# A change to a kernel

A Trainium2 kernel in raw Bass. Each change is traced through the code before it is run; then its result is given, and at the end why.

## The inputs

From the reference program:

~~~python
kernel_name = 'mk_seq_preln_d2_jaxref_r4_9c5523'
~~~

The reference program's inputs, by name, type and shape:

~~~text
L0_attn_x: float32 [16, 512, 256]
L0_attn_Wq: float32 [256, 256]
L0_attn_bq: float32 [256]
L0_attn_Wk: float32 [256, 256]
L0_attn_bk: float32 [256]
L0_attn_Wv: float32 [256, 256]
L0_attn_bv: float32 [256]
L0_attn_Wo: float32 [256, 256]
L0_attn_bo: float32 [256]
L0_ffn_W_r: float32 [256, 256]
L0_ffn_W_k: float32 [256, 256]
L0_ffn_W_v: float32 [256, 256]
L0_ffn_mu_r: float32 [256]
L0_ffn_mu_k: float32 [256]
L1_attn_q_w: float32 [256, 256]
L1_attn_k_w: float32 [256, 256]
L1_attn_v_w: float32 [256, 256]
L1_attn_o_w: float32 [256, 256]
L1_ffn_wf: float32 [256, 256]
L1_ffn_uf: float32 [256, 256]
L1_ffn_bf: float32 [256]
L1_ffn_wi: float32 [256, 256]
L1_ffn_ui: float32 [256, 256]
L1_ffn_bi: float32 [256]
L1_ffn_wc: float32 [256, 256]
L1_ffn_uc: float32 [256, 256]
L1_ffn_bc: float32 [256]
L1_ffn_wo: float32 [256, 256]
L1_ffn_uo: float32 [256, 256]
L1_ffn_bo: float32 [256]
L1_ffn_in_c: float32 [256]
~~~

## The kernel

This version passes the check below.

~~~python
import concourse.bass as bass
from concourse import mybir
from contextlib import ExitStack
TERM = 16
Q_TERMS = (0, 1, 2, 0, 1, 0)
K_TERMS = (0, 0, 0, 1, 1, 2)
ROW_EXTRA = 6 * TERM
ROWS_ALIBI = 6
ROW_MAX = ROW_EXTRA + ROWS_ALIBI
ROWS = ROW_MAX + 2
W_NAMES = ("q0", "k0", "v0", "o0", "fr", "fk", "fv", "q1", "k1", "v1", "o1",
           "wf", "uf", "wi", "ui", "wc", "uc", "wo", "uo")
COL_NAMES = ("bq", "bk", "mu_r", "mu_k", "bf", "bi", "bc", "in_c")
ROW_NAMES = ("bv", "bo", "bo_rnn")
BEATS = 32
HALF_MAX = 20
LOOP_START = 2
B_TOTAL = 16
DENSE_BANKS = 3
LAST_BUFFERS = 4
def _steps():
    table = [[[] for _ in range(BEATS)] for _ in (0, 1)]
    def put(slot, beat, kind, layer, off, index=0):
        table[slot][beat].append((kind, layer, off, index))
    for slot in (0, 1):
        e_layer, e_off, m_layer, m_off = SLOTS[slot]
        p_layer, p_off, pm_layer, pm_off = SLOTS[1 - slot]
        before = 0 if slot else -1
        put(slot, 2, "back", p_layer, p_off + before, 3)
        for g in range(3):
            put(slot, 8 * g + 11, "back", e_layer, e_off, g)
        put(slot, 0, "maxT", pm_layer, pm_off + before, 1)
        put(slot, HALF_MAX, "maxT", m_layer, m_off, 0)
    put(0, 2, "norm1", 0, 1)
    put(0, 3, "unit1", 0, 1)
    for k in (0, 1):
        put(0, k, "v", 1, -1, k)
        put(0, 3 + k, "onT", 1, -2, k)
        put(0, 5 + k, "proj", 1, -2, k)
        put(0, 6 + k, "nT1", 0, 1, k)
        put(0, 10 + k, "nT4", 1, -2, k)
        put(0, 25 + 2 * k, "zo", 1, -2, k)
    put(0, 6, "norm4", 1, -2)
    put(0, 7, "unit4", 1, -2)
    for k, beat in enumerate((8, 9, 17, 18)):
        put(0, beat, "qk", 0, 1, k)
        put(0, beat + 2, "mid", 0, 1, k)
    for k, beat in enumerate((11, 13, 15, 19, 21, 23)):
        put(0, beat, "gates", 1, -2, k)
        put(0, beat + 1, "gates_end", 1, -2, k)
    put(0, 24, "recur", 1, -2)
    for k in (0, 1):
        put(1, 3 + k, "onT", 0, 0, k)
        put(1, 5 + k, "proj", 0, 0, k)
        put(1, 9 + 12 * k, "v", 0, 1, k)
        put(1, 10 + k, "nT2", 0, 0, k)
        put(1, 14 + k, "fk", 0, 0, k)
        put(1, 16 + k, "fr", 0, 0, k)
        put(1, 18 + k, "fv", 0, 0, k)
        put(1, 23 + k, "nT3", 0, 0, k)
    put(1, 6, "norm2", 0, 0)
    put(1, 7, "unit2", 0, 0)
    put(1, 11, "mix", 0, 0)
    put(1, 19, "norm3", 0, 0)
    put(1, 20, "unit3", 0, 0)
    for k in range(4):
        put(1, 25 + k, "qk", 1, 0, k)
        put(1, 27 + k, "mid", 1, 0, k)
    return table
SLOTS = ((0, 0, 1, -1), (1, -1, 0, 1))
BANKED = ("v", "onT", "proj", "nT1", "nT2", "nT3", "nT4", "gates", "zo", "qk", "fk", "fr", "fv", "back", "maxT")
STEPS = _steps()
ORDER = [s for slot in STEPS for beat in slot for s in beat if s[0] in BANKED]
PLACE = {s: n for n, s in enumerate(ORDER)}
assert len(PLACE) == len(ORDER)
IN_TURN = -(-len(ORDER) // DENSE_BANKS) * DENSE_BANKS
ORDER += [None] * (IN_TURN - len(ORDER))
OTHER_EXP = (-2, 1)
OTHER_MAX = (-2, 1)
MAX_START = (5, 0)
def max_units(slot, beat):
    start = MAX_START[slot]
    edge = lambda t: max(0, t - start) * 32 // (BEATS - start)
    units = range(edge(beat), edge(beat + 1))
    return units[:len(units) - len(units) // 2], units[len(units) - len(units) // 2:]
PER_SEQ = dict(x_in=16, res_in=16, bias_added=1, x2_stored=16, x2_in=16, x3_stored=16, zo_stored=16,
               shifted_a=4, shifted=4, square=2, ffn_out=2, keep=1, new=1, state=1)
for _n in "1234":
    PER_SEQ.update({"stats" + _n: 4, "moments" + _n: 4, "eps" + _n: 1, "rstd" + _n: 1, "normed" + _n: 4,
                    f"nT{_n}_full": 2, f"nT{_n}_out": 2})
for _l in "01":
    PER_SEQ.update({k + _l: n for k, n in dict(
        v_full=2, v_out=2, onT_full=2, onT_out=2, proj_full=2, proj_out=2, qk_full=4, qk_high=4, qk_out=4,
        qk_mid=4, qk_low=4, back_full=4, recip=4, back_out=4, maxT_full=2, maxT_out=2, max_high=2, max_low=2,
        av_full=16, av_out=4,
        q_stored=16, k_stored=16, stack_lo=144, stack_hi=144, rows_lo=32, rows_hi=32).items()})
for _l in "01":
    for _b in "ab":
        PER_SEQ.update({k + _b + _l: 32 for k in ("max_full", "max_out", "score_full", "exp_out")})
PER_SEQ.update(gates_full1=6, gates_out1=6, zo_full1=2, zo_out1=2, fk_full0=2, fk_out0=2, fr_full0=2, fr_out0=2,
               fv_full0=2, fv_out0=2)
def freed_by(step):
    kind, layer, _, index = step
    name = kind + "_out" if kind[0] == "n" else f"{kind}_out{layer}"
    return name, index + 1
def sequence_stack_kernel(nc, x, weights, columns, rows, ident_f, ident_b, causal, extra_q, extra_k, out):
    fp32, bf16 = mybir.dt.float32, mybir.dt.bfloat16
    ALU, ACT = mybir.AluOpType, mybir.ActivationFunctionType
    AX_X = mybir.AxisListType.X
    B, S, D = x.shape
    assert B == B_TOTAL
    H, HD = 16, 16
    V_HEAD = HD + 1
    V_ROW = V_HEAD * (H - 1) + 32
    NT = S // 128
    NC = D // 128
    EPS = 1e-5
    SCALE = float(HD) ** -0.5
    parts_dram = [[nc.dram_tensor(f"parts_{n}{layer}", (3, NC * 128, S), bf16, kind="Internal").ap() for n in "qk"]
                  for layer in (0, 1)]
    x2_dram = nc.dram_tensor("x_after_layer0", (B, S, D), fp32, kind="Internal").ap()
    x3_dram = nc.dram_tensor("x_after_attention1", (B, S, D), fp32, kind="Internal").ap()
    zo_dram = nc.dram_tensor("output_gate_input", (B, S, D), fp32, kind="Internal").ap()
    ctx = ExitStack()
    with ctx:
        def sb(name, shape, dt=fp32):
            return ctx.enter_context(nc.sbuf_tensor(name, shape, dt))
        W = sb("W", [128, len(W_NAMES), NC, D])
        col = sb("col", [128, len(COL_NAMES), NC])
        half = sb("half", [128, 2, NC])
        one_minus = sb("one_minus", [128, 2, NC])
        row = sb("row", [128, len(ROW_NAMES), D])
        idf = sb("idf", [128, 128])
        idb = sb("idb", [128, 128], bf16)
        msk = sb("msk", [128, 128], bf16)
        zero_col = sb("zero_col", [128, 1])
        x_sb = sb("x_sb", [128, NT, D])
        xres = [sb("xres0", [128, NT, D]), sb("xres1", [128, NT, D])]
        stat = sb("stat", [128, NT, 6])
        mom = sb("mom", [128, NT, 2])
        var_eps = sb("var_eps", [128, NT])
        minus_half = sb("minus_half", [128, NT])
        rstd = sb("rstd", [128, NT])
        eps = sb("eps", [128, NT])
        credit_cell = sb("credit_cell", [128, 2 + LAST_BUFFERS])
        wait_cell = sb("wait_cell", [128, 2])
        h_sb = sb("h_sb", [128, NT, D])
        on = [sb("on0", [128, NT, D]), sb("on1", [128, NT, D])]
        hT = sb("hT", [128, NC, S + 1])
        hN = sb("hN", [128, NC, S])
        rest = sb("rest", [128, 2, S])
        parts = sb("parts", [128, 2, 3, NC, S], bf16)
        Qs = [sb(f"Qs{n}", [128, H, S], bf16) for n in (0, 1)]
        Ks = [sb(f"Ks{n}", [128, H, S], bf16) for n in (0, 1)]
        V = [sb(f"V{n}", [128, NT, V_ROW]) for n in (0, 1)]
        mx = [sb(f"mx{n}", [128, 2, NT, 8]) for n in (0, 1)]
        mparts = sb("mparts", [128, NT, 2, 8], bf16)
        mT = sb("mT", [16, S], bf16)
        P = sb("P", [128, 2, 4, S])
        oT = sb("oT", [128, S])
        rcp = sb("rcp", [128, NT, 4])
        mix = sb("mix", [128, 2, NC, S])
        act2 = sb("act2", [128, NC, S])
        gate_r = sb("gate_r", [128, NT, D])
        c2 = sb("c2", [128, NC, S])
        SC = ctx.enter_context(nc.psum_tensor("SC", [128, 2, S], fp32))
        MX = ctx.enter_context(nc.psum_tensor("MX", [128, 2, S], fp32))
        AV = ctx.enter_context(nc.psum_tensor("AV", [128, S], fp32))
        DN = ctx.enter_context(nc.psum_tensor("DN", [128, DENSE_BANKS, S], fp32))
        sem = {n: ctx.enter_context(nc.semaphore(n)) for n in PER_SEQ}
        for n in ("consts_in", "memsets", "halves", "state_set", "cu_full", "cu_out",
                  "zsum", "ztanh", "zfinal",
                  *(f"z_{n}{p}" for n in ("in", "stored") for p in range(LAST_BUFFERS))):
            sem[n] = ctx.enter_context(nc.semaphore(n))
        def w(name):
            return W[:, W_NAMES.index(name), :, :]
        def c_(name, c):
            i = COL_NAMES.index(name)
            return col[:, i, c:c + 1]
        credited = ("state", "x3_stored", *(f"z_stored{p}" for p in range(LAST_BUFFERS)))
        class Turn:
            def __init__(self, eng):
                self.eng, self.n, self.i = eng, {}, None
            def done(self, ins, name, by=1):
                self.n[name] = self.n.get(name, 0) + by
                ins.then_inc(sem[name], by)
            def need(self, name, off, n):
                value = self.i * PER_SEQ[name] + (off * PER_SEQ[name] + n + (name in credited))
                if isinstance(value, int):
                    value = min(value, B * PER_SEQ[name] + (name in credited))
                else:
                    assert (LOOP_START + off) * PER_SEQ[name] + n + (name in credited) > 0, name
                if not isinstance(value, int) or value > 0:
                    self.eng.wait_ge(sem[name], value)
            def has(self, off):
                return not isinstance(self.i, int) or 0 <= self.i + off < B
            def steps(self, slot, beat):
                for step in STEPS[slot][beat]:
                    if self.has(step[2]):
                        yield step
            def run(self, body):
                for i in range(-1, LOOP_START):
                    self.i = i
                    body()
                self.n = {}
                with self.eng.Fori(LOOP_START, B - 1) as i:
                    self.i = i
                    body()
                for name, n in self.n.items():
                    assert n == PER_SEQ[name], (name, n, PER_SEQ[name])
                for i in (B - 1, B, B + 1):
                    self.i = i
                    body()
        def bank(step):
            return DN[:, PLACE[step] % DENSE_BANKS, :]
        def heads_of_V(layer, k):
            tiles = V[layer][:, 2 * k:2 * k + 2, 0:V_HEAD * H]
            return tiles.rearrange("p t (h d) -> p t h d", d=V_HEAD)[:, :, :, 0:HD]
        def token_tiles(ap):
            return ap.rearrange("p (t d) -> p t d", d=D)
        def dram(ap, i):
            if isinstance(i, int):
                return ap[i].rearrange("(t p) d -> p t d", p=128)
            return ap[bass.ds(i, 1)].rearrange("o (t p) d -> p (o t) d", p=128)
        def gate_in(p):
            return Ks[0][:].rearrange("p h n -> p (h n)").bitcast(fp32)[:, p * NT * D:(p + 1) * NT * D]
        def x_last(p):
            return Qs[0][:].rearrange("p h n -> p (h n)").bitcast(fp32)[:, p * NT * D:(p + 1) * NT * D]
        block = ctx.enter_context(nc.Block())
        @block.sync
        def _(sp):
            for dst, src in ((W[:], weights.rearrange("w (c p) n -> p w c n", p=128)),
                             (col[:], columns),
                             (idf[:], ident_f), (idb[:], ident_b), (msk[:], causal),
                             (Qs[0][ROW_EXTRA:ROWS], extra_q[0]), (Qs[1][ROW_EXTRA:ROWS], extra_q[1]),
                             (Ks[0][ROW_EXTRA:ROWS], extra_k), (Ks[1][ROW_EXTRA:ROWS], extra_k)):
                sp.dma_start(dst, src).then_inc(sem["consts_in"], 16)
            for r in range(len(ROW_NAMES)):
                sp.dma_start(row[:, r, :], rows[r:r + 1, :].partition_broadcast(128)).then_inc(sem["consts_in"], 16)
            t = Turn(sp)
            where = {}
            def at(off):
                return where[off]
            def store_parts(layer, off, sides=(0, 1)):
                for side in sides:
                    t.need(f"qk_low{layer}", off, 2 * side + 2)
                    t.done(sp.dma_start(parts_dram[layer][side].rearrange("t (c p) n -> p t c n", p=128),
                                        parts[:, side]), "qk"[side] + f"_stored{layer}", 16)
            def load_stack(layer, off, hi):
                if hi:
                    for b in "ab":
                        t.need(f"score_full{b}{layer}", off - 1, 32)
                else:
                    t.need(f"q_stored{layer}", off, 16)
                    t.need(f"k_stored{layer}", off, 16)
                heads = slice(8 * hi, 8 * hi + 8)
                for side in (0, 1):
                    src = parts_dram[layer][side]
                    dst = (Qs, Ks)[side][layer]
                    runs = ([(k, p, 1) for k, p in enumerate(K_TERMS)] if side
                            else [(0, 0, 3), (3, 0, 2), (5, 0, 1)])
                    for k, p, m in runs:
                        t.done(sp.dma_start(dst[TERM * k:TERM * (k + m), heads],
                                            src[p:p + m].rearrange("t (d h) n -> (t d) h n", h=H)[:, heads]),
                               ("stack_lo", "stack_hi")[hi] + str(layer), 16)
            def load_max_rows(layer, off, hi):
                t.need(f"maxT_out{layer}", off, hi + 1)
                for part in (0, 1):
                    t.done(sp.dma_start(Qs[layer][ROW_MAX + part:ROW_MAX + part + 1, 8 * hi:8 * hi + 8],
                                        mT[8 * part:8 * part + 8, :]), ("rows_lo", "rows_hi")[hi] + str(layer), 16)
            def slot0():
                if t.has(0):
                    load_max_rows(0, 0, 1)
                if t.has(-1):
                    load_stack(1, -1, 1)
                if t.has(-2):
                    t.need("x3_stored", -3, 16)
                    t.done(sp.dma_start(xres[1][:], dram(x2_dram, at(-2))), "x2_in", 16)
                if t.has(0):
                    t.need("x2_stored", -1, 16)
                    t.done(sp.dma_start(xres[0][:], dram(x, at(0))), "res_in", 16)
                if t.has(1):
                    store_parts(0, 1, (0,))
                if t.has(-1):
                    load_max_rows(1, -1, 0)
                if t.has(-2):
                    t.need("proj_out1", -2, 2)
                    t.done(sp.dma_start(dram(x3_dram, at(-2)), xres[1][:]), "x3_stored", 16)
                if t.has(1):
                    store_parts(0, 1, (1,))
                    load_stack(0, 1, 0)
                if t.has(-2):
                    t.need("zo_out1", -2, 2)
                    t.done(sp.dma_start(dram(zo_dram, at(-2)), gate_r[:]), "zo_stored", 16)
            def slot1():
                if t.has(-1):
                    load_max_rows(1, -1, 1)
                if t.has(1):
                    load_stack(0, 1, 1)
                    load_max_rows(0, 1, 0)
                if t.has(0):
                    t.need("normed3", 0, 4)
                    t.done(sp.dma_start(dram(x2_dram, at(0)), xres[0][:]), "x2_stored", 16)
                    store_parts(1, 0)
                    load_stack(1, 0, 0)
            def turn():
                for off in (-2, 0):
                    where[off] = t.i + off if isinstance(t.i, int) else sp.snap(t.i + off)
                slot0()
                slot1()
            t.run(turn)
            for b in "ab":
                sp.wait_ge(sem[f"score_full{b}0"], 32 * B)
                sp.wait_ge(sem[f"max_full{b}0"], 32 * B)
            sp.wait_ge(sem["x3_stored"], 16 * B + 1)
            sp.wait_ge(sem["zo_stored"], 16 * B)
            with sp.Fori(0, B // LAST_BUFFERS) as i:
                numbers = [sp.snap(LAST_BUFFERS * i + p) for p in range(LAST_BUFFERS)]
                for p, n in enumerate(numbers):
                    sp.wait_ge(sem[f"z_stored{p}"], 16 * i + 1)
                    sp.dma_start(token_tiles(gate_in(p)), dram(zo_dram, n)).then_inc(sem[f"z_in{p}"], 16)
                    sp.dma_start(token_tiles(x_last(p)), dram(x3_dram, n)).then_inc(sem[f"z_in{p}"], 16)
            for p in range(LAST_BUFFERS):
                sp.wait_ge(sem[f"z_stored{p}"], 16 * (B // LAST_BUFFERS) + 1)
        @block.gpsimd
        def _(pool):
            pool.wait_ge(sem["memsets"], N_MEMSETS)
            pool.wait_ge(sem["consts_in"], CONSTS)
            t = Turn(pool)
            def step(kind, layer, off, k):
                if kind[:4] == "norm":
                    n = kind[4]
                    t.need("moments" + n, off, 4)
                    t.done(pool.tensor_tensor(var_eps[:], mom[:, :, 1], eps[:], ALU.add), "eps" + n)
                    t.need("eps" + n, off, 1)
                    t.done(pool.tensor_tensor(rstd[:], var_eps[:], minus_half[:], ALU.pow), "rstd" + n)
                elif kind == "mid":
                    side, c = k // 2, k % 2
                    t.need(f"qk_mid{layer}", off, k + 1)
                    if k == 3:
                        for b in "ab":
                            t.need(f"score_full{b}{layer}", off - 1, 16)
                    t.done(pool.tensor_tensor(parts[:, side, 2, c, :], rest[:, k % 2, :], parts[:, side, 1, c, :],
                                              ALU.subtract), f"qk_low{layer}")
                elif kind == "fk":
                    t.need("fk_out0", off, k + 1)
                    t.done(pool.tensor_tensor(act2[:, k, :], act2[:, k, :], act2[:, k, :], ALU.mult), "square")
            def turn():
                for slot in (0, 1):
                    for beat in range(BEATS):
                        if slot == 0 and beat == 20 and t.has(0):
                            t.need("res_in", 0, 16)
                            for tt in range(NT):
                                ins = pool.tensor_tensor(xres[0][:, tt, :], xres[0][:, tt, :], row[:, 1, :], ALU.add)
                            t.done(ins, "bias_added")
                        for s in t.steps(slot, beat):
                            step(*s)
            t.run(turn)
            pool.wait_ge(sem["cu_out"], 2)
            with pool.Fori(0, B // LAST_BUFFERS) as i:
                for p in range(LAST_BUFFERS):
                    pool.wait_ge(sem[f"z_in{p}"], 32 * i + 32)
                    pool.tensor_tensor(gate_in(p), gate_in(p), h_sb[:].rearrange("p t d -> p (t d)"), ALU.add)\
                        .then_inc(sem["zsum"], 1)
        @block.scalar
        def _(act):
            act.wait_ge(sem["memsets"], N_MEMSETS)
            act.wait_ge(sem["consts_in"], CONSTS)
            act.wait_ge(sem["halves"], N_HALVES)
            t = Turn(act)
            def exp_unit(layer, off, u):
                g, kt, pair = u // 8, u // 2 % 4, u % 2
                if u >= 4 and pair == 0:
                    t.need(f"av_full{layer}", off, u // 2 - 1)
                elif pair == 0:
                    t.need(f"av_full{1 - layer}", off + OTHER_EXP[layer], 15 + u // 2)
                n = queries(layer, kt)
                for a in (0, 1):
                    t.need(f"score_full{'ab'[a]}{layer}", off, u + 1)
                    t.done(act.activation(P[:, kt % 2, 2 * pair + a, 0:n], SC[:, a, 0:n], ACT.Exp, scale=SCALE),
                           f"exp_out{'ab'[a]}{layer}")
            def unload(layer, off, g):
                if g:
                    t.need(f"back_full{layer}", off, g)
                else:
                    t.need(f"back_full{1 - layer}", off + OTHER_EXP[layer], 4)
                t.need(f"av_full{layer}", off, 4 * g + 4)
                t.done(act.activation(oT[:], AV[:], ACT.Copy), f"av_out{layer}")
            def step(kind, layer, off, k):
                o = bank((kind, layer, off, k)) if kind in BANKED else None
                both = slice(2 * k, 2 * k + 2)
                if kind in ("onT", "nT1", "nT2", "nT3", "nT4"):
                    tag = str(layer) if kind == "onT" else ""
                    t.need(kind + "_full" + tag, off, k + 1)
                    dst = hN[:, k, :] if kind in ("nT1", "nT3") else hT[:, k, 1:S + 1]
                    t.done(act.activation(dst, o, ACT.Copy), kind + "_out" + tag)
                    if kind == "nT2":
                        for m in (1, 0):
                            t.done(act.activation(mix[:, m, k, :], o, ACT.Copy, scale=c_(("mu_r", "mu_k")[m], k)),
                                   "shifted_a")
                elif kind == "qk":
                    side, c = k // 2, k % 2
                    t.need(f"qk_full{layer}", off, k + 1)
                    bias = c_(("bq", "bk")[side], c) if layer == 0 else zero_col[:]
                    t.done(act.activation(parts[:, side, 0, c, :], o, ACT.Identity, bias=bias), f"qk_high{layer}")
                elif kind == "maxT":
                    t.need(f"maxT_full{layer}", off, k + 1)
                    t.done(act.activation(mT[:], o[0:16, :].bitcast(bf16)[:, 0:S], ACT.Copy), f"maxT_out{layer}")
                elif kind == "v" and layer == 1:
                    t.need("v_full1", off, k + 1)
                    t.done(act.activation(heads_of_V(1, k), o.rearrange("p (t h d) -> p t h d", t=2, d=HD), ACT.Copy),
                           "v_out1")
                elif kind == "mid":
                    t.need(f"qk_out{layer}", off, k + 1)
                    t.done(act.activation(parts[:, k // 2, 1, k % 2, :], rest[:, k % 2, :], ACT.Copy), f"qk_mid{layer}")
                elif kind == "fr":
                    if k == 0:
                        t.need("zo_stored", off - 2, 16)
                    t.need("fr_full0", off, k + 1)
                    t.done(act.activation(gate_r[:, both, :], token_tiles(o), ACT.Tanh, scale=0.5), "fr_out0")
                elif kind == "gates_end":
                    gate, c = k // 2, k % 2
                    o = bank(("gates", layer, off, k))
                    t.need("gates_full1", off, k + 1)
                    dst, bias, scale = ((mix[:, 0, c, :], half[:, 0, c:c + 1], 0.5),
                                        (mix[:, 1, c, :], half[:, 1, c:c + 1], 0.5),
                                        (act2[:, c, :], c_("bc", c), 1.0))[gate]
                    t.done(act.activation(dst, o, ACT.Tanh, bias=bias, scale=scale), "gates_out1")
                elif kind == "zo":
                    t.need("zo_full1", off, k + 1)
                    t.done(act.activation(gate_r[:, both, :], token_tiles(o), ACT.Copy), "zo_out1")
            def turn():
                for slot in (0, 1):
                    e_layer, e_off, _, _ = SLOTS[slot]
                    p_layer, p_off, _, _ = SLOTS[1 - slot]
                    before = 0 if slot else -1
                    if slot == 0 and t.has(1):
                        t.need("normed1", 0, 4)
                        t.done(act.dma_start(x_sb[:], dram(x, t.i + 1 if isinstance(t.i, int) else act.snap(t.i + 1))),
                               "x_in", 16)
                    for beat in range(BEATS):
                        if t.has(e_off):
                            exp_unit(e_layer, e_off, beat)
                        if beat == 1 and t.has(p_off + before):
                            unload(p_layer, p_off + before, 3)
                        if beat in (9, 17, 25) and t.has(e_off):
                            unload(e_layer, e_off, beat // 8 - 1)
                        for s in t.steps(slot, beat):
                            step(*s)
            t.run(turn)
            with act.Fori(0, B // LAST_BUFFERS) as i:
                numbers = [act.snap(LAST_BUFFERS * i + p) for p in range(LAST_BUFFERS)]
                def store(p):
                    act.wait_ge(sem["zfinal"], LAST_BUFFERS * i + p + 1)
                    act.dma_start(dram(out, numbers[p]), token_tiles(x_last(p))).then_inc(sem[f"z_stored{p}"], 16)
                for p in range(LAST_BUFFERS):
                    act.wait_ge(sem["zsum"], LAST_BUFFERS * i + p + 1)
                    act.activation(gate_in(p), gate_in(p), ACT.Tanh).then_inc(sem["ztanh"], 1)
                    if p:
                        store(p - 1)
                store(LAST_BUFFERS - 1)
        @block.vector
        def _(dve):
            for buf, value in ((hT[:, :, 0:1], 0.0), (zero_col[:], 0.0), (V[0][:], 1.0), (V[1][:], 1.0), (minus_half[:], -0.5), (c2[:], 0.0), (eps[:], EPS)):
                dve.memset(buf, value).then_inc(sem["memsets"], 1)
            for i, n in enumerate(credited[1:]):
                dve.memset(credit_cell[:, i:i + 1], 0.0).then_inc(sem[n], 1)
            dve.wait_ge(sem["memsets"], N_MEMSETS)
            dve.wait_ge(sem["consts_in"], CONSTS)
            i_mu, i_f = COL_NAMES.index("mu_r"), COL_NAMES.index("bf")
            dve.tensor_scalar(one_minus[:], col[:, i_mu:i_mu + 2, :], -1.0, 1.0, ALU.mult, ALU.add).then_inc(sem["halves"], 1)
            dve.tensor_scalar(half[:], col[:, i_f:i_f + 2, :], 0.5, None, ALU.mult).then_inc(sem["halves"], 1)
            for name in ("uf", "ui", "uc", "uo"):
                dve.tensor_scalar(w(name), w(name), 0.5, None, ALU.mult).then_inc(sem["halves"], 1)
            for c in range(NC):
                dve.tensor_scalar(c2[:, c, :], c2[:, c, :], c_("in_c", c), 2.0, ALU.add, ALU.mult).then_inc(sem["halves"], 1)
            dve.wait_ge(sem["halves"], N_HALVES)
            dve.memset(credit_cell[:, 1 + LAST_BUFFERS:2 + LAST_BUFFERS], 0.0).then_inc(sem["state"], 1)
            t = Turn(dve)
            def norm(n, off, src):
                for tt in range(NT):
                    t.done(dve.bn_stats(stat[:, tt, :], src[:, tt, :]), "stats" + n)
                t.need("stats" + n, off, 4)
                dve.memset(wait_cell[:, 1:2], 0.0)
                for tt in range(NT):
                    t.done(dve.bn_aggr(mom[:, tt, :], stat[:, tt, :]), "moments" + n)
            def normed(n, off, src):
                t.need("rstd" + n, off, 1)
                for tt in range(NT):
                    t.done(dve.tensor_scalar(h_sb[:, tt, :], src[:, tt, :], mom[:, tt, 0:1], rstd[:, tt:tt + 1],
                                             ALU.subtract, ALU.mult), "normed" + n)
            def max_unit(layer, off, u):
                pair, qt = u // 4, u % 4
                for a in (0, 1):
                    t.need(f"max_full{'ab'[a]}{layer}", off, u + 1)
                    h = 2 * (pair % 4) + a
                    t.done(dve.reduce_max(mx[layer][:, pair // 4, qt, h:h + 1], MX[:, a, 0:keys(layer, qt)], axis=AX_X),
                           f"max_out{'ab'[a]}{layer}")
            def max_parts(layer, off, hi):
                for b in "ab":
                    t.need(f"max_out{b}{layer}", off, 16 * (hi + 1))
                t.done(dve.tensor_scalar(mparts[:, :, 0, :], mx[layer][:, hi], -1.0, None, ALU.mult), f"max_high{layer}")
                t.need(f"max_high{layer}", off, hi + 1)
                t.done(dve.scalar_tensor_tensor(mparts[:, :, 1, :], mx[layer][:, hi], -1.0, mparts[:, :, 0, :],
                                                ALU.mult, ALU.subtract), f"max_low{layer}")
            def step(kind, layer, off, k):
                o = bank((kind, layer, off, k)) if kind in BANKED else None
                both = slice(2 * k, 2 * k + 2)
                if kind == "v" and layer == 0:
                    t.need("v_full0", off, k + 1)
                    for a in (0, 1):
                        ins = dve.tensor_tensor(heads_of_V(0, k)[:, a],
                                                o[:, a * D:(a + 1) * D].rearrange("p (h d) -> p h d", d=HD),
                                                row[:, 0, :].rearrange("p (h d) -> p h d", d=HD), ALU.add)
                    t.done(ins, "v_out0")
                elif kind == "qk":
                    side, c = k // 2, k % 2
                    t.need(f"qk_high{layer}", off, k + 1)
                    if k >= 2:
                        t.need(f"qk_low{layer}", off, k - 1)
                    bias = c_(("bq", "bk")[side], c) if layer == 0 else zero_col[:]
                    t.done(dve.scalar_tensor_tensor(rest[:, k % 2, :], o, bias, parts[:, side, 0, c, :],
                                                    ALU.add, ALU.subtract), f"qk_out{layer}")
                elif kind == "back":
                    t.need(f"back_full{layer}", off, k + 1)
                    if k:
                        t.need(f"back_out{layer}", off, k)
                    else:
                        t.need(f"back_out{1 - layer}", off + OTHER_EXP[layer], 4)
                    back = o.rearrange("p (t h m) -> p t h m", h=4, m=32)
                    t.done(dve.reciprocal(rcp[:], back[:, :, :, HD]), f"recip{layer}")
                    t.need(f"recip{layer}", off, k + 1)
                    t.done(dve.tensor_tensor(
                        on[layer][:, :, 4 * HD * k:4 * HD * (k + 1)].rearrange("p t (h d) -> p t h d", d=HD),
                        back[:, :, :, 0:HD], rcp[:].unsqueeze(3).to_broadcast([128, NT, 4, HD]), ALU.mult),
                        f"back_out{layer}")
                elif kind == "proj":
                    if k == 0:
                        t.need("x2_in", off, 16) if layer else t.need("bias_added", off, 1)
                    t.need(f"proj_full{layer}", off, k + 1)
                    t.done(dve.tensor_tensor(xres[layer][:, both, :], token_tiles(o), xres[layer][:, both, :], ALU.add),
                           f"proj_out{layer}")
                elif kind == "norm1":
                    t.need("x_in", off, 16)
                    norm("1", off, x_sb)
                elif kind in ("norm2", "norm4"):
                    t.need(f"proj_out{layer}", off, 2)
                    norm(kind[4], off, xres[layer])
                elif kind == "norm3":
                    t.need("ffn_out", off, 2)
                    norm("3", off, xres[0])
                elif kind[:4] == "unit":
                    normed(kind[4], off, x_sb if kind[4] == "1" else xres[layer])
                elif kind == "mix":
                    t.need("nT2_out", off, 2)
                    t.need("shifted_a", off, 4)
                    for n, m in enumerate((1, 0)):
                        for c in range(NC):
                            t.done(dve.scalar_tensor_tensor(mix[:, m, c, :], hT[:, c, 0:S], one_minus[:, m, c:c + 1],
                                                            mix[:, m, c, :], ALU.mult, ALU.add), "shifted")
                elif kind == "fk":
                    t.need("fk_full0", off, k + 1)
                    t.done(dve.tensor_scalar(act2[:, k, :], o, 0.0, None, ALU.max), "fk_out0")
                elif kind == "fv":
                    t.need("fv_full0", off, k + 1)
                    t.need("fr_out0", off, k + 1)
                    t.done(dve.scalar_tensor_tensor(gate_r[:, both, :], gate_r[:, both, :], 1.0, token_tiles(o),
                                                    ALU.add, ALU.mult), "fv_out0")
                    t.need("fv_out0", off, k + 1)
                    t.done(dve.scalar_tensor_tensor(xres[0][:, both, :], gate_r[:, both, :], 0.5, xres[0][:, both, :],
                                                    ALU.mult, ALU.add), "ffn_out")
                elif kind == "recur":
                    t.need("gates_out1", off, 6)
                    t.done(dve.scalar_tensor_tensor(c2[:], mix[:, 0], 1.0, c2[:], ALU.add, ALU.mult), "keep")
                    t.done(dve.scalar_tensor_tensor(act2[:], mix[:, 1], 1.0, act2[:], ALU.add, ALU.mult), "new")
                    t.need("new", off, 1)
                    t.need("keep", off, 1)
                    t.done(dve.scalar_tensor_tensor(c2[:], c2[:], 0.5, act2[:], ALU.mult, ALU.add), "state")
            def turn():
                for slot in (0, 1):
                    e_layer, e_off, m_layer, m_off = SLOTS[slot]
                    p_layer, p_off, pm_layer, pm_off = SLOTS[1 - slot]
                    before = 0 if slot else -1
                    for beat in range(BEATS):
                        if beat == 0 and t.has(pm_off + before):
                            max_parts(pm_layer, pm_off + before, 1)
                        if beat == HALF_MAX and t.has(m_off):
                            max_parts(m_layer, m_off, 0)
                        first, second = max_units(slot, beat)
                        if t.has(m_off):
                            for u in first:
                                max_unit(m_layer, m_off, u)
                        if beat:
                            for s in t.steps(slot, beat - 1):
                                step(*s)
                        if t.has(m_off):
                            for u in second:
                                max_unit(m_layer, m_off, u)
                    for s in t.steps(slot, BEATS - 1):
                        step(*s)
            t.run(turn)
            for i in range(2):
                dve.wait_ge(sem["cu_full"], i + 1)
                for a in (0, 1):
                    ins = dve.tensor_tensor(h_sb[:, 2 * i + a, :], DN[:, i, a * D:(a + 1) * D], row[:, 2, :], ALU.add)
                ins.then_inc(sem["cu_out"], 1)
            with dve.Fori(0, B // LAST_BUFFERS) as i:
                for p in range(LAST_BUFFERS):
                    dve.wait_ge(sem["ztanh"], LAST_BUFFERS * i + p + 1)
                    dve.tensor_tensor(x_last(p), x_last(p), gate_in(p), ALU.add).then_inc(sem["zfinal"], 1)
        @block.tensor
        def _(pe):
            pe.wait_ge(sem["memsets"], N_MEMSETS)
            pe.wait_ge(sem["consts_in"], CONSTS)
            pe.wait_ge(sem["halves"], N_HALVES)
            t = Turn(pe)
            def take_bank(step):
                n = PLACE[step]
                for back in range(DENSE_BANKS, 2 * IN_TURN, DENSE_BANKS):
                    turns, at = divmod(n - back, IN_TURN)
                    old = ORDER[at]
                    if old is not None and t.has(old[2] + turns):
                        name, count = freed_by(old)
                        t.need(name, old[2] + turns, count)
                        break
                return bank(step)
            def transposes(o, src, c):
                for tt in range(NT):
                    ins = pe.transpose(o[:, 128 * tt:128 * tt + 128], src[:, tt, 128 * c:128 * c + 128], idf[:])
                return ins
            def features(o, name, c, rhs, start=True, stop=True):
                for kc in range(NC):
                    ins = pe.matmul(o, w(name)[:, kc, 128 * c:128 * c + 128], rhs(kc),
                                    start=start and kc == 0, stop=stop and kc == NC - 1)
                return ins
            def tokens(o, name, i, lhs):
                for a in (0, 1):
                    for kc in range(NC):
                        ins = pe.matmul(o[:, a * D:(a + 1) * D], lhs(kc, slice(128 * (2 * i + a), 128 * (2 * i + a) + 128)),
                                        w(name)[:, kc, :], start=kc == 0, stop=kc == NC - 1)
                return ins
            def hT_all(kc):
                return hT[:, kc, 1:S + 1]
            def hN_all(kc):
                return hN[:, kc, :]
            def hN_tile(kc, tile):
                return hN[:, kc, tile]
            def hT_tile(kc, tile):
                return hT[:, kc, 1 + tile.start:1 + tile.stop]
            def step(kind, layer, off, k):
                L = str(layer)
                if kind == "gates_end":
                    t.need("nT4_out", off, 2)
                    t.done(features(bank(("gates", layer, off, k)), "w" + "fic"[k // 2], k % 2, hT_all, start=False),
                           "gates_full1")
                if kind not in BANKED:
                    return
                o = take_bank((kind, layer, off, k))
                if kind[:2] == "nT":
                    t.need("normed" + kind[2], off, 4)
                    t.done(transposes(o, h_sb, k), kind + "_full")
                elif kind == "onT":
                    t.need("back_out" + L, off, 2 * k + 2)
                    t.done(transposes(o, on[layer], k), "onT_full" + L)
                elif kind == "proj":
                    t.need("onT_out" + L, off, 2)
                    t.done(tokens(o, "o" + L, k, hT_tile), "proj_full" + L)
                elif kind == "qk":
                    t.need(("nT1_out", "nT3_out")[layer], off, 2)
                    t.done(features(o, "qk"[k // 2] + L, k % 2, hN_all), "qk_full" + L)
                elif kind == "v":
                    t.done(tokens(o, "v" + L, k, hN_tile), "v_full" + L)
                elif kind == "fk":
                    t.need("shifted", off, 2)
                    t.done(features(o, "fk", k, lambda kc: mix[:, 1, kc, :]), "fk_full0")
                elif kind == "fr":
                    t.need("shifted", off, 4)
                    t.done(tokens(o, "fr", k, lambda kc, tile: mix[:, 0, kc, tile]), "fr_full0")
                elif kind == "fv":
                    t.need("square", off, 2)
                    t.done(tokens(o, "fv", k, lambda kc, tile: act2[:, kc, tile]), "fv_full0")
                elif kind == "gates":
                    t.need("state", off - 1, 1)
                    features(o, "u" + "fic"[k // 2], k % 2, lambda kc: c2[:, kc, :], stop=False)
                elif kind == "zo":
                    t.done(tokens(o, "wo", k, hT_tile), "zo_full1")
                elif kind == "maxT":
                    t.need("max_low" + L, off, k + 1)
                    for tt in range(NT):
                        ins = pe.transpose(o[0:16, :].bitcast(bf16)[:, 128 * tt:128 * tt + 128],
                                           mparts[:, tt].rearrange("p a h -> p (a h)"), idb[:])
                    t.done(ins, "maxT_full" + L)
                elif kind == "back":
                    t.need("av_out" + L, off, k + 1)
                    for tt in range(NT):
                        ins = pe.transpose(o[:, 128 * tt:128 * tt + 128], oT[:, 128 * tt:128 * tt + 128], idf[:])
                    t.done(ins, "back_full" + L)
            def max_scores(layer, off, u, a):
                pair, qt = u // 4, u % 4
                if u == a == 0:
                    t.need(f"stack_lo{layer}", off, 144)
                if u == 16 and a == 0:
                    t.need(f"stack_hi{layer}", off, 144)
                if u:
                    t.need(f"max_out{'ab'[a]}{layer}", off, u)
                else:
                    t.need(f"max_out{'ab'[a]}{1 - layer}", off + OTHER_MAX[layer], 32)
                n = keys(layer, qt)
                K = ROW_MAX if layer else ROW_EXTRA
                h = 2 * pair + a
                ins = pe.matmul(MX[:, a, 0:n], Qs[layer][0:K, h, 128 * qt:128 * qt + 128], Ks[layer][0:K, h, 0:n],
                                start=True, stop=layer == 0)
                if layer == 1:
                    ins = pe.matmul(MX[:, a, n - 128:n], idb[:], msk[:], start=False, stop=True)
                t.done(ins, f"max_full{'ab'[a]}{layer}")
            def exp_scores(layer, off, u, a):
                g, kt, pair = u // 8, u // 2 % 4, u % 2
                if u in (0, 16) and a == 0:
                    t.need(f"rows_{'hi' if u else 'lo'}{layer}", off, 32)
                if u:
                    t.need(f"exp_out{'ab'[a]}{layer}", off, u)
                else:
                    t.need(f"exp_out{'ab'[a]}{1 - layer}", off + OTHER_EXP[layer], 32)
                n = queries(layer, kt)
                h = 4 * g + 2 * pair + a
                ins = pe.matmul(SC[:, a, 0:n], Ks[layer][0:ROWS, h, 128 * kt:128 * kt + 128],
                                Qs[layer][0:ROWS, h, S - n:S], start=True, stop=layer == 0)
                if layer == 1:
                    ins = pe.matmul(SC[:, a, 0:128], msk[:], idb[:], start=False, stop=True)
                t.done(ins, f"score_full{'ab'[a]}{layer}")
            def with_values(layer, off, m):
                g, kt = m // 4, m % 4
                for b in "ab":
                    t.need(f"exp_out{b}{layer}", off, 2 * m + 2)
                if g and kt == 0:
                    t.need(f"av_out{layer}", off, g)
                elif kt == 0:
                    t.need(f"av_out{1 - layer}", off + OTHER_EXP[layer], 4)
                n = queries(layer, kt)
                for j in range(4):
                    ins = pe.matmul(AV[32 * j:32 * j + 32, S - n:S], V[layer][:, kt, V_HEAD * (4 * g + j):V_HEAD * (4 * g + j) + 32],
                                    P[:, kt % 2, j, 0:n], start=kt == 0, stop=kt == NT - 1)
                t.done(ins, f"av_full{layer}")
            def turn():
                for slot in (0, 1):
                    e_layer, e_off, m_layer, m_off = SLOTS[slot]
                    p_layer, p_off, _, _ = SLOTS[1 - slot]
                    before = 0 if slot else -1
                    for beat in range(BEATS):
                        first, second = max_units(slot, beat)
                        for a in (0, 1):
                            if t.has(e_off):
                                exp_scores(e_layer, e_off, beat, a)
                            if t.has(m_off):
                                for u in first:
                                    max_scores(m_layer, m_off, u, a)
                        if beat == 0 and t.has(p_off + before):
                            with_values(p_layer, p_off + before, 15)
                        if beat and beat % 2 == 0 and t.has(e_off):
                            with_values(e_layer, e_off, beat // 2 - 1)
                        if t.has(m_off):
                            for u in second:
                                for a in (0, 1):
                                    max_scores(m_layer, m_off, u, a)
                        for s in t.steps(slot, beat):
                            step(*s)
            t.run(turn)
            pe.wait_ge(sem["state"], B + 1)
            pe.wait_ge(sem["zo_out1"], 2 * B)
            for i in range(2):
                tokens(DN[:, i, :], "uo", i, lambda kc, tile: c2[:, kc, tile]).then_inc(sem["cu_full"], 1)
N_MEMSETS = 7
N_HALVES = 8
CONSTS = 16 * 12
def queries(layer, kt):
    return 512 - 128 * kt if layer else 512
def keys(layer, qt):
    return 128 * (qt + 1) if layer else 512
def _split(a, dtype):
    import numpy as np
    parts = []
    for _ in range(3):
        p = a.astype(dtype)
        parts.append(p)
        a = a - p.astype(np.float64)
    return parts
def _constants():
    import numpy as np
    bf = mybir.dt.np(mybir.dt.bfloat16)
    H, S = 16, 512
    ratio = 2.0 ** (-8.0 / H)
    slopes = np.array([ratio ** (i + 1) for i in range(H)], np.float32).astype(np.float64)
    line = 4.0 * slopes[:, None] * np.arange(S)[None, :]
    n = ROWS - ROW_EXTRA
    q = np.zeros((2, n, H, S), bf)
    k = np.zeros((n, H, S), bf)
    for i, (kp, qp) in enumerate(zip(_split(line, bf), _split(-line, bf))):
        q[1, i], k[i] = 1.0, kp
        q[1, 3 + i], k[3 + i] = qp, 1.0
    k[ROWS_ALIBI:] = 1.0
    causal = np.where(np.arange(128)[None, :] > np.arange(128)[:, None], -1e30, 0.0).astype(bf)
    return dict(ident_f=np.eye(128, dtype=np.float32), ident_b=np.eye(128).astype(bf), causal=causal,
                extra_q=q, extra_k=k)
def kernel(**inputs):
    import numpy as np
    import concourse.bacc as bacc
    from concourse.bass_utils import run_bass_kernel_spmd
    a = {n: np.asarray(v) for n, v in inputs.items()}
    d_major = np.arange(256).reshape(16, 16).T.reshape(-1)
    weights = np.stack([
        a["L0_attn_Wq"][:, d_major], a["L0_attn_Wk"][:, d_major], a["L0_attn_Wv"], a["L0_attn_Wo"],
        a["L0_ffn_W_r"].T, a["L0_ffn_W_k"].T, a["L0_ffn_W_v"].T,
        a["L1_attn_q_w"][:, d_major], a["L1_attn_k_w"][:, d_major], a["L1_attn_v_w"], a["L1_attn_o_w"],
        a["L1_ffn_wf"].T, a["L1_ffn_uf"].T, a["L1_ffn_wi"].T, a["L1_ffn_ui"].T,
        a["L1_ffn_wc"].T, a["L1_ffn_uc"].T, a["L1_ffn_wo"].T, a["L1_ffn_uo"].T])
    columns = np.stack([a["L0_attn_bq"][d_major], a["L0_attn_bk"][d_major], a["L0_ffn_mu_r"], a["L0_ffn_mu_k"],
                        a["L1_ffn_bf"], a["L1_ffn_bi"], a["L1_ffn_bc"], a["L1_ffn_in_c"]])
    columns = columns.reshape(len(COL_NAMES), 2, 128).transpose(2, 0, 1)
    rows = np.stack([a["L0_attn_bv"], a["L0_attn_bo"], a["L1_ffn_bo"]])
    arrays = dict(x=a["L0_attn_x"], weights=weights, columns=columns, rows=rows, **_constants())
    arrays = {n: np.ascontiguousarray(v) for n, v in arrays.items()}
    nc = bacc.Bacc("TRN2", target_bir_lowering=False, num_devices=1)
    args = [nc.dram_tensor(n, v.shape, mybir.dt.from_np(v.dtype), kind="ExternalInput").ap()
            for n, v in arrays.items()]
    out = nc.dram_tensor("out", arrays["x"].shape, mybir.dt.float32, kind="ExternalOutput").ap()
    sequence_stack_kernel(nc, *args, out)
    result = run_bass_kernel_spmd(nc, [arrays], core_ids=[0])
    return result.results[0]["out"]
~~~

## The check

Each version is built for the chip and then run in the instruction-level simulator with its race detector on. The run must end, and the outputs must be finite and agree with the reference within bounds. A version can fail by a data race, a semaphore race, a deadlock, NaN or inf, wrong values, a read of memory that it has not written, or a refusal by the build. The simulator fills memory that was never written with NaN and refuses most reads of bytes that still belong to an earlier tile.

## Change 1, to the kernel above

~~~diff
--- before.py
+++ after.py
@@ -48,11 +48,12 @@
     for k, beat in enumerate((11, 13, 15, 19, 21, 23)):
         put(0, beat, "gates", 1, -2, k)
         put(0, beat + 1, "gates_end", 1, -2, k)
-    put(0, 24, "recur", 1, -2)
+    put(0, 24, "recur", 1, -2, 0)
+    put(0, 25, "recur", 1, -2, 1)
     for k in (0, 1):
         put(1, 3 + k, "onT", 0, 0, k)
         put(1, 5 + k, "proj", 0, 0, k)
-        put(1, 9 + 12 * k, "v", 0, 1, k)
+        put(1, 8 + 4 * k, "v", 0, 1, k)
         put(1, 10 + k, "nT2", 0, 0, k)
         put(1, 14 + k, "fk", 0, 0, k)
         put(1, 16 + k, "fr", 0, 0, k)
@@ -60,7 +61,8 @@
         put(1, 23 + k, "nT3", 0, 0, k)
     put(1, 6, "norm2", 0, 0)
     put(1, 7, "unit2", 0, 0)
-    put(1, 11, "mix", 0, 0)
+    put(1, 12, "mix", 0, 0, 0)
+    put(1, 13, "mix", 0, 0, 1)
     put(1, 19, "norm3", 0, 0)
     put(1, 20, "unit3", 0, 0)
     for k in range(4):
@@ -77,12 +79,14 @@
 ORDER += [None] * (IN_TURN - len(ORDER))
 OTHER_EXP = (-2, 1)
 OTHER_MAX = (-2, 1)
-MAX_START = (5, 0)
+MAX_COUNTS = (
+    (0, 0, 0, 0, 0, 1, 1, 0, 1, 1, 1, 1, 2, 1, 2, 2, 2, 1, 1, 1, 2, 1, 2, 1, 2, 1, 0, 1, 1, 1, 1, 1),
+    (1, 1, 1, 1, 1, 1, 1, 0, 0, 1, 1, 1, 0, 0, 1, 2, 2, 2, 1, 0, 0, 1, 1, 1, 1, 2, 2, 2, 2, 1, 1, 0))
+assert all(len(c) == BEATS and sum(c) == 32 and sum(c[:HALF_MAX]) >= 16 for c in MAX_COUNTS)
 def max_units(slot, beat):
-    start = MAX_START[slot]
-    edge = lambda t: max(0, t - start) * 32 // (BEATS - start)
-    units = range(edge(beat), edge(beat + 1))
-    return units[:len(units) - len(units) // 2], units[len(units) - len(units) // 2:]
+    edge = sum(MAX_COUNTS[slot][:beat])
+    units = range(edge, edge + MAX_COUNTS[slot][beat])
+    return units[:1], units[1:]
 PER_SEQ = dict(x_in=16, res_in=16, bias_added=1, x2_stored=16, x2_in=16, x3_stored=16, zo_stored=16,
                shifted_a=4, shifted=4, square=2, ffn_out=2, keep=1, new=1, state=1)
 for _n in "1234":
@@ -102,7 +106,10 @@
 def freed_by(step):
     kind, layer, _, index = step
     name = kind + "_out" if kind[0] == "n" else f"{kind}_out{layer}"
-    return name, index + 1
+    signals = [(name, index + 1)]
+    if kind == "nT2":
+        signals.append(("shifted_a", 2 * index + 2))
+    return signals
 def sequence_stack_kernel(nc, x, weights, columns, rows, ident_f, ident_b, causal, extra_q, extra_k, out):
     fp32, bf16 = mybir.dt.float32, mybir.dt.bfloat16
     ALU, ACT = mybir.AluOpType, mybir.ActivationFunctionType
@@ -477,9 +484,10 @@
             dve.wait_ge(sem["halves"], N_HALVES)
             dve.memset(credit_cell[:, 1 + LAST_BUFFERS:2 + LAST_BUFFERS], 0.0).then_inc(sem["state"], 1)
             t = Turn(dve)
-            def norm(n, off, src):
-                for tt in range(NT):
+            def stats(n, off, src, tiles):
+                for tt in tiles:
                     t.done(dve.bn_stats(stat[:, tt, :], src[:, tt, :]), "stats" + n)
+            def moments(n, off):
                 t.need("stats" + n, off, 4)
                 dve.memset(wait_cell[:, 1:2], 0.0)
                 for tt in range(NT):
@@ -540,24 +548,22 @@
                     t.need(f"proj_full{layer}", off, k + 1)
                     t.done(dve.tensor_tensor(xres[layer][:, both, :], token_tiles(o), xres[layer][:, both, :], ALU.add),
                            f"proj_out{layer}")
-                elif kind == "norm1":
-                    t.need("x_in", off, 16)
-                    norm("1", off, x_sb)
-                elif kind in ("norm2", "norm4"):
-                    t.need(f"proj_out{layer}", off, 2)
-                    norm(kind[4], off, xres[layer])
-                elif kind == "norm3":
-                    t.need("ffn_out", off, 2)
-                    norm("3", off, xres[0])
+                    t.need(f"proj_out{layer}", off, k + 1)
+                    stats("24"[layer], off, xres[layer], (2 * k, 2 * k + 1))
+                elif kind[:4] == "norm":
+                    if kind == "norm1":
+                        t.need("x_in", off, 16)
+                        stats("1", off, x_sb, range(NT))
+                    moments(kind[4], off)
                 elif kind[:4] == "unit":
                     normed(kind[4], off, x_sb if kind[4] == "1" else xres[layer])
                 elif kind == "mix":
                     t.need("nT2_out", off, 2)
-                    t.need("shifted_a", off, 4)
-                    for n, m in enumerate((1, 0)):
-                        for c in range(NC):
-                            t.done(dve.scalar_tensor_tensor(mix[:, m, c, :], hT[:, c, 0:S], one_minus[:, m, c:c + 1],
-                                                            mix[:, m, c, :], ALU.mult, ALU.add), "shifted")
+                    t.need("shifted_a", off, 3 + k)
+                    m = 1 - k
+                    for c in range(NC):
+                        t.done(dve.scalar_tensor_tensor(mix[:, m, c, :], hT[:, c, 0:S], one_minus[:, m, c:c + 1],
+                                                        mix[:, m, c, :], ALU.mult, ALU.add), "shifted")
                 elif kind == "fk":
                     t.need("fk_full0", off, k + 1)
                     t.done(dve.tensor_scalar(act2[:, k, :], o, 0.0, None, ALU.max), "fk_out0")
@@ -569,13 +575,17 @@
                     t.need("fv_out0", off, k + 1)
                     t.done(dve.scalar_tensor_tensor(xres[0][:, both, :], gate_r[:, both, :], 0.5, xres[0][:, both, :],
                                                     ALU.mult, ALU.add), "ffn_out")
+                    t.need("ffn_out", off, k + 1)
+                    stats("3", off, xres[0], (2 * k, 2 * k + 1))
                 elif kind == "recur":
+                    if k == 1:
+                        t.need("new", off, 1)
+                        t.need("keep", off, 1)
+                        t.done(dve.scalar_tensor_tensor(c2[:], c2[:], 0.5, act2[:], ALU.mult, ALU.add), "state")
+                        return
                     t.need("gates_out1", off, 6)
                     t.done(dve.scalar_tensor_tensor(c2[:], mix[:, 0], 1.0, c2[:], ALU.add, ALU.mult), "keep")
                     t.done(dve.scalar_tensor_tensor(act2[:], mix[:, 1], 1.0, act2[:], ALU.add, ALU.mult), "new")
-                    t.need("new", off, 1)
-                    t.need("keep", off, 1)
-                    t.done(dve.scalar_tensor_tensor(c2[:], c2[:], 0.5, act2[:], ALU.mult, ALU.add), "state")
             def turn():
                 for slot in (0, 1):
                     e_layer, e_off, m_layer, m_off = SLOTS[slot]
@@ -620,8 +630,8 @@
                     turns, at = divmod(n - back, IN_TURN)
                     old = ORDER[at]
                     if old is not None and t.has(old[2] + turns):
-                        name, count = freed_by(old)
-                        t.need(name, old[2] + turns, count)
+                        for name, count in freed_by(old):
+                            t.need(name, old[2] + turns, count)
                         break
                 return bank(step)
             def transposes(o, src, c):
~~~

### Trace

1. The diff in order.
- `recur` becomes index 0 at slot 0 beat 24 and index 1 at beat 25 (`c2`, `act2`, `mix`).
- Layer-0 `v` moves from slot 1 beats 9, 21 to 8, 12 (`DN` bank order, `hN`, `V[0]`).
- `mix` becomes index 0 at beat 12 and index 1 at beat 13.
- `MAX_COUNTS` replaces the computed spread of max units (`MX`, `max_full`, `max_out`).
- `freed_by` returns a list, with `shifted_a` added for `nT2`.
- `norm` splits into `stats` and `moments`; stats 2, 4 move into `proj`, stats 3 into `fv` (`stat`, `xres`).
- The DVE `mix` and `recur` bodies split by `k`; `take_bank` loops over the list.

2. Counts. Slot 0: beats 0-19 add to 18 and beats 20-31 add 14, giving 32. Slot 1: beats 0-19 add to 18, the rest 14, giving 32. The assert holds. `max_parts(..., 0)` at beat 20 needs `max_out` of 16 and DVE has finished 18 units; at the next slot's beat 0 it needs 32. No beat exceeds 2 units, and `units[:1], units[1:]` agrees between PE and DVE.

3. Does a max unit now wait on a load that comes too late? Unit 0 stays at slot 0 beat 5 and slot 1 beat 0. Unit 16 falls at slot 0 beat 18 and slot 1 beat 17. `stack_hi1` is SP's second job in slot 0, after `maxT_out0` from beat 0; `stack_hi0` needs `score_full` 32 of slot 0, already issued. Neither depends on a later PE instruction. Within a beat, PE's second unit needs `max_out` of the first, which DVE does before `step` of beat-1. No cycle.

4. Bank order in slot 1 is now: maxT, back(0,3), onT0, onT1, proj0, proj1, v0, nT2_0, back(1,0), nT2_1, v1, fk0, fk1, fr0, fr1, fv0, back(1,1), fv1, maxT, nT3_0, nT3_1, qk0, qk1, back(1,2), qk2, qk3. The number of banked steps and both ends of the list are unchanged, so in the loop trips cross-turn lookbacks and the positive-value assert in `need` see the same old steps. Three places back: v0 waits onT1, nT2_1 waits `v_out0` 1 (DVE beat 9), v1 waits nT2_0, fk0 waits back(1,0) (DVE beat 12), fk1 waits nT2_1, fr0 waits `v_out0` 2 (DVE beat 13). Each producer depends only on earlier PE work.

5. Is the new `shifted_a` count right? ACT per `nT2` k issues `nT2_out` and then two `shifted_a`, m = 1 then 0. Index 0 needs 2, index 1 needs 4, exactly the last read of that bank. One engine makes all increments, in order, so no foreign increment meets the wait. At `i = 2` the value is 2*4+2 = 10, positive for the assert.

6. `mix` halves. For k = 0, `m = 1` and the wait is `shifted_a` 3: the ACT order is mix[1,0], mix[0,0], mix[1,1], mix[0,1], so 3 covers both chunks of m = 1. The fourth write may still run, but into mix[0,1], which DVE does not touch yet. k = 1 waits for 4. `nT2_out` 2 covers both `hT` chunks. `fk` needs `shifted` 2, now the two m = 1 writes; `fr` needs 4. The total of 4 per sequence satisfies the final assert in `run`.

7. Does moving v overwrite live data? `V[0]` was last read by `with_values(0, 0, 15)` on PE at slot 1 beat 0. DVE writes only after `v_full0`, issued later on PE; the Trainium skill's TensorE page says matmuls complete in program order. `hN` is rewritten by `nT3` at beats 23-24, after v at 12. For readers next turn: DVE writes v1 in beat 13, and PE waits afterwards for `max_out` of later units and `max_low0`, which covers even `i = -1` where `fr0` is absent.

8. Suspicion: zero-count beats remove hidden DVE-behind-PE ordering. The newly zero beats with steps behind them are slot 0: 7, 26, and slot 1: 7, 8, 12, 13, 19, 20. The sharp case is `unit4`, which writes `h_sb` in DVE beat 8 of slot 0, while `nT1_1` reads `h_sb` on PE in beat 7 with no named wait. Slot 0 count at beat 8 is 1, in `first`; DVE waits for a `max_full` that PE issues after `nT1_1`. Both steps coexist only for i from 2 to B-2, where `has(-1)` is true. The ordering survives.

9. The others. Slot 1 beat 8 runs `unit2` over `h_sb`: `recur` has waited `gates_out1` 6, behind nT4 on PE, and DVE's layer-0 `qk` steps waited for results behind nT1. Beat 7 runs proj1 and norm2, gated by `proj_full`. Beats 12, 13 run back and v1, gated by their own fulls, and mix0, gated by `nT2_out` 2 and `shifted_a` 3. Beat 20 runs back and fv1, gated by their own fulls, and norm3, which waits for `stats3` 4. `unit3` in beat 21 follows `mix`, which waited `nT2_out` 2. `mparts` is rewritten at beat 0 after units of beats 21-30, which follow maxT of beat 20 on PE.

10. `stat` reuse. Stats 4 start in DVE beat 6 of slot 0 over tiles that `bn_aggr` of norm1 read in beat 3. In between, `unit1` in beat 4 waits `rstd1`, which depends on `moments1` 4, so those reads are complete. Stats 2 come after `unit4`, stats 3 after `unit2`, stats 1 after `unit3`: the same chain each time. The shared beats keep put order: proj1 before norm4 and norm2, fv1 before norm3. Offsets match, so `has` agrees.

11. Read after write on DVE. The skill's VectorE page warns that its drain does not make this safe. `proj` waits `proj_out` k+1 and `fv` waits `ffn_out` k+1 before `bn_stats`; these cover exactly tiles 2k and 2k+1. `moments` keeps `stats` 4 and the `wait_cell` memset. `"24"[layer]` gives "2" for layer 0 and "4" for layer 1. The 4 increments per sequence hold.

12. `recur`. `keep` and `new` run in DVE beat 25, `state` in beat 26 after waiting both. Between them only max units touch DVE, using `mx` and `MX`. `act2` and `c2` have no other writer before fk; PE `gates` waits `state` of off-1 and the tail waits B+1. Beat 31 steps are drained unchanged.

13. Forecast: a pass. The riskiest access is `normed4` writing `h_sb` against PE's `nT1` reads; it is closed by the max unit that `MAX_COUNTS[0][8] = 1` keeps in front of `unit4`.

Verdict before the run: it passes the check (chance of passing: 88 in 100).

### Result

The version passed the check.

## Why change 1 passed

A near version failed with a data race:

~~~text
PsumBankConflict: PSUM bank conflict (core 0): PE WRITE(DN) and the earlier Activation READ(DN) both use PSUM bank 7, partitions 0-31, and nothing orders them: the earlier instruction is Activation instruction #97 and engine PE is only synchronized with Activation instructions through #95.
Prior Instruction I-924 : ACT Activation out=[dt.float32@mix_set:[[2048, 128], [1, 512]]] in=[dt.float32@DN_set+1024:[[1536, 128], [1, 512]], 0, dt.float32@col_set+4:[[16, 128], [1, 1]], 0] func=ActivationFunctionType.Copy  update:S[shifted_a]++1
[cut]
~~~

From that version to this one:

~~~diff
--- before.py
+++ after.py
@@ -107,5 +107,8 @@
     kind, layer, _, index = step
     name = kind + "_out" if kind[0] == "n" else f"{kind}_out{layer}"
-    return name, index + 1
+    signals = [(name, index + 1)]
+    if kind == "nT2":
+        signals.append(("shifted_a", 2 * index + 2))
+    return signals
 def sequence_stack_kernel(nc, x, weights, columns, rows, ident_f, ident_b, causal, extra_q, extra_k, out):
     fp32, bf16 = mybir.dt.float32, mybir.dt.bfloat16
@@ -628,6 +631,6 @@
                     old = ORDER[at]
                     if old is not None and t.has(old[2] + turns):
-                        name, count = freed_by(old)
-                        t.need(name, old[2] + turns, count)
+                        for name, count in freed_by(old):
+                            t.need(name, old[2] + turns, count)
                         break
                 return bank(step)
~~~

The tightest place is the `DN` bank that `nT2` fills. ACT reads it three times: the copy to `hT`, which signals `nT2_out`, then two scaled copies that signal `shifted_a`. With `v` index 1 at beat 12, that step takes the bank of `nT2` index 0 three places later. In the kernel before the change those banks went to `fk` index 0 and `fr` index 0, whose waits on `shifted` 2 and 4 came after DVE had waited for `shifted_a` 4.

`signals.append(("shifted_a", 2 * index + 2))` now holds the next writer until the second scaled copy is done. The near version waits only for `nT2_out`. Its message shows this: PE is synchronized through Activation #95, while #97 still reads `DN_set+1024` and signals `shifted_a`. The output `mix_set` and `col_set+4` make #97 the `m = 0`, chunk 0 copy. The PE writer is cut; it is likely `v` index 1 at `i = 0`, where `has(-1)` is false and no layer-1 `exp_out` wait covers ACT.

The rule comes from the message: a PE write and an earlier ACT read of one bank and the same 32-partition quadrant need an order. The PSUM page says such a collision is a hardware error.

The trace in hindsight. The forecast was right. Steps 4 and 5 decide it: step 4 finds that `v` index 1 follows `nT2` index 0 in its bank, step 5 that counts 2 and 4 reach the last read. Step 5 does not say which waits of `fk` and `fr` gave this order before.

Step 12 is false: "Between them only max units touch DVE". `MAX_COUNTS[0][25]` is 1 and runs in `first`, before `recur` index 0; beat 26 has 0. No max unit lies between; the waits on `new` and `keep` still order the pair.

Step 13 misjudges the risk in "The riskiest access is `normed4`": its account of `h_sb` holds, but the near version failed on the `nT2` bank. The pass settles the `h_sb` doubt of step 8 for the simulator.

To carry over. When steps that share PSUM banks in turn are reordered, list every read of each bank and check that the new next writer waits for the last one, also in the first trips where other steps and their waits are absent.
